# A change to a kernel

A Trainium2 kernel in Tile for eight cores. Each change is traced through the code before it is run; then its result is given, and at the end why.

## The inputs

From the reference program:

~~~python
kernel_name = 'mk_adaln_d1_jaxref_r8_6d157e'
~~~

The reference program's inputs, by name, type and shape, before any split over the cores:

~~~text
L0_attn_x: bfloat16 [2, 1024, 128]
L0_attn_Wk: bfloat16 [128, 128]
L0_attn_Wq: bfloat16 [128, 128]
L0_attn_Wv: bfloat16 [128, 128]
L0_attn_Wo: bfloat16 [128, 128]
L0_attn_bo: bfloat16 [128]
L0_attn_kln_w: bfloat16 [8]
L0_attn_kln_b: bfloat16 [8]
L0_attn_qln_w: bfloat16 [8]
L0_attn_qln_b: bfloat16 [8]
L0_ffn_router_w: bfloat16 [128, 8]
L0_ffn_w1: bfloat16 [8, 128, 512]
L0_ffn_b1: bfloat16 [8, 512]
L0_ffn_w2: bfloat16 [8, 512, 128]
L0_ffn_b2: bfloat16 [8, 128]
L0_c: bfloat16 [2, 128]
L0_wmod: bfloat16 [128, 768]
~~~

## The kernel

This version passes the check below.

~~~python
import numpy as np
import ml_dtypes
import concourse.bass as bass
import concourse.tile as tile
from concourse import mybir
from concourse.kernels.custom_comms.mesh import tile_mesh_allgather_device
F32 = mybir.dt.float32
BF = mybir.dt.bfloat16
U32 = mybir.dt.uint32
ACT = mybir.ActivationFunctionType
OP = mybir.AluOpType
AX = mybir.AxisListType
ENG = mybir.EngineType
GROUPS = [list(range(8))]
P = 128
EPS = 1e-5
ACT_EXPERTS = ((5, 7), (0, 2, 4, 6))
def input_shard_spec():
    return {
        "L0_attn_x": ("core_a", None, None),
        "L0_c": ("core_a", None),
    }
def _const_table():
    p = np.arange(P)
    ident = np.eye(P)
    cen = ident - (p[:, None] // 8 == p[None, :] // 8) / 8.0
    blk8 = (p[:, None] // 8 == p[None, :] // 8) / 8.0
    strict = (p[:, None] < p[None, :]) * 1.0
    hm = (p[:, None] // 8 == np.arange(16)[None, :]) * 1.0
    io = np.broadcast_to(np.arange(8.0)[None, :], (P, 8))
    sel = np.array([[0.0 if q % 8 in s else 1.0 for s in ACT_EXPERTS] for q in p])
    return np.concatenate([ident, cen, blk8, strict, hm, io, sel], 1).astype(ml_dtypes.bfloat16)
def _core_table():
    out = np.zeros((8, P, P + 24))
    k = np.arange(P)
    m = np.arange(32)
    for pid in range(8):
        b, j = pid // 4, pid % 4
        out[pid, :32, :P] = np.where(k[None, :] <= 4 * m[:, None] + j, 0.0, -1.0e30)
        for r in range(8):
            rb, rj = r // 4, r % 4
            out[pid, :, P + r] = rb == b
            out[pid, :, P + 8 + r] = rb == b and rj <= j
            out[pid, :, P + 16 + r] = rb < b
    return out.astype(ml_dtypes.bfloat16)
def kernel(tc: tile.TileContext, ins: dict, outs: list) -> None:
    nc = tc.nc
    x = ins["L0_attn_x"]
    out = outs[0]
    pid = nc.partition_id()
    j = pid % 4
    ctab = nc.inline_tensor(_const_table(), name="ctab")
    ptab = nc.inline_tensor(_core_table(), name="ptab")
    with (
        tc.tile_pool(name="cst", bufs=1) as cst,
        tc.tile_pool(name="wk", bufs=2) as wk,
        tc.tile_pool(name="pp", bufs=4) as pp,
        tc.tile_pool(name="sc", bufs=2, space=bass.MemoryType.PSUM) as scp,
        tc.tile_pool(name="nd", bufs=1, space=bass.MemoryType.PSUM) as ndp,
        tc.tile_pool(name="mm", bufs=3, space=bass.MemoryType.PSUM) as mmp,
    ):
        xa = cst.tile([P, 8, P], BF, name="xa")
        x3 = x[0].rearrange("(k p) d -> p k d", p=P)
        cT = cst.tile([P, 1], BF, name="cT")
        ct = cst.tile([P, 4 * P + 26], BF, name="ct")
        wmod = cst.tile([P, 6 * P], BF, name="wmod")
        wkq = cst.tile([P, 2, P], BF, name="wkq")
        wv = cst.tile([P, P], BF, name="wv")
        nc.sync.dma_start(xa[:, 0:2, :], x3[:, 0:2, :])
        nc.scalar.dma_start(xa[:, 2:4, :], x3[:, 2:4, :])
        nc.scalar.dma_start(cT[:], ins["L0_c"][:, :].rearrange("a d -> d a"))
        nc.sync.dma_start(ct[:], ctab[:, :])
        nc.sync.dma_start(wmod[:, 0 : 2 * P], ins["L0_wmod"][:, 0 : 2 * P])
        nc.sync.dma_start(wkq[:, 0, :], ins["L0_attn_Wk"][:, :])
        nc.sync.dma_start(wkq[:, 1, :], ins["L0_attn_Wq"][:, :])
        nc.sync.dma_start(xa[:, 4:8, :], x3[:, 4:8, :])
        nc.sync.dma_start(wv[:], ins["L0_attn_Wv"][:, :])
        nc.sync.dma_start(wmod[:, 2 * P : 6 * P], ins["L0_wmod"][:, 2 * P : 6 * P])
        ident = ct[:, 0:P]
        cen = ct[:, P : 2 * P]
        blk8 = ct[:, 2 * P : 3 * P]
        strict = ct[:, 3 * P : 4 * P]
        hmask = ct[:, 4 * P : 4 * P + 16]
        eidx = ct[:, 4 * P + 16 : 4 * P + 24]
        esel = ct[:, 4 * P + 24 : 4 * P + 26]
        lnw = cst.tile([P, 4], BF, name="lnw")
        for i, n in enumerate(["L0_attn_kln_w", "L0_attn_qln_w", "L0_attn_qln_b"]):
            src = ins[n][:]
            nc.gpsimd.dma_start(
                lnw[:, i : i + 1],
                bass.AP(tensor=src.tensor, offset=src.offset, ap=[[0, 16], [1, 8], [1, 1]]),
            )
        pt = cst.tile([P, P + 24], BF, name="pt")
        nc.sync.dma_start(pt[:], ptab[bass.ds(pid, 1), :, :].rearrange("a p f -> (a p) f"))
        cmask = pt[:, 0:P]
        wo = cst.tile([P, P], BF, name="wo")
        nc.sync.dma_start(wo[:], ins["L0_attn_Wo"][:, :])
        bo = cst.tile([P, P], BF, name="bo")
        nc.sync.dma_start(bo[:], ins["L0_attn_bo"][:].partition_broadcast(P))
        xq = cst.tile([P, 2, P], BF, name="xq")
        nc.sync.dma_start(
            xq[:].unsqueeze(2),
            x[0].rearrange("(q p j) d -> p q j d", q=2, j=4)[:, :, bass.ds(j, 1), :],
        )
        rw = cst.tile([P, 8], BF, name="rw")
        nc.sync.dma_start(rw[:], ins["L0_ffn_router_w"][:, :])
        b1n = cst.tile([P, 512], BF, name="b1n")
        nc.gpsimd.memset(b1n[:], 0.0)
        nc.sync.dma_start(b1n[0:8, :], ins["L0_ffn_b1"][:, :])
        b2t = cst.tile([P, P], BF, name="b2t")
        nc.gpsimd.memset(b2t[:], 0.0)
        nc.sync.dma_start(b2t[0:8, :], ins["L0_ffn_b2"][:, :])
        w1 = cst.tile([P, 8, 512], BF, name="w1")
        w2 = cst.tile([P, 8, 4, P], BF, name="w2")
        for e in range(0, 8, 2):
            nc.sync.dma_start(w1[:, e : e + 2, :], ins["L0_ffn_w1"][e : e + 2].rearrange("e d f -> d e f"))
            nc.sync.dma_start(
                w2[:, e : e + 2], ins["L0_ffn_w2"][e : e + 2].rearrange("e (p t) d -> p e t d", t=4)
            )
        w1v = w1[:].rearrange("p e (f t) -> p e t f", t=4)
        order = tc.manual_schedule(engines={ENG.PE, ENG.Activation, ENG.DVE, ENG.Pool})
        order.__enter__()
        nc.scalar.preload_act_table_set("natural_log_exp_and_others")
        wz = cst.tile([P, P], BF, name="wz")
        nc.vector.memset(wz[:], 0.0)
        def warm(k):
            wp = mmp.tile([P, P], F32, tag="mm", name="wp")
            for _ in range(4 * k):
                nc.tensor.matmul(wp[:], wz[:], wz[:], start=True, stop=True)
        epsc = cst.tile([P, 1], F32, name="epsc")
        nc.vector.memset(epsc[:], EPS)
        nhalf = cst.tile([P, 1], F32, name="nhalf")
        nc.vector.memset(nhalf[:], -0.5)
        c01 = cst.tile([P, 2, 2], F32, name="c01")
        nc.vector.memset(c01[:, :, 0:1], 0.0)
        nc.vector.memset(c01[:, :, 1:2], 1.0)
        vx = cst.tile([P, 8, 16, 9], BF, name="vx")
        nc.vector.memset(vx[:, :, :, 8:9], 1.0)
        pbd = cst.tile([P, 3, 2, 8, P], BF, name="pbd")
        for i in range(3):
            nc.vector.memset(pbd[:, i, :, :, 0 : 32 * (i + 1)], 0.0)
        ones = cst.tile([P, P], BF, name="ones")
        nc.gpsimd.memset(ones[:], 1.0)
        hmx = cst.tile([P, 16, P], BF, name="hmx")
        for hh in range(2):
            nc.gpsimd.tensor_copy(
                hmx[:, 8 * hh : 8 * hh + 8], hmask[:, 8 * hh : 8 * hh + 8].unsqueeze(2).to_broadcast([P, 8, P])
            )
        qsc = cst.tile([P, 2], F32, name="qsc")
        kws = wk.tile([P, 1], F32, name="kws")
        nc.gpsimd.tensor_scalar(kws[:], lnw[:, 0:1], 8.0 ** -0.5, None, OP.mult)
        nc.gpsimd.tensor_tensor(qsc[:], lnw[:, 1:3], kws[:].to_broadcast([P, 2]), OP.mult)
        kone = cst.tile([P, 1], F32, name="kone")
        nc.gpsimd.memset(kone[:], 0.0)
        bnd = wk.tile([P, 2], F32, name="bnd")
        bt = cst.tile([P, 1], BF, name="bt")
        flag = cst.tile([P, 1], mybir.dt.int32, name="flag")
        nc.gpsimd.tensor_tensor(bnd[:], qsc[:], qsc[:], OP.mult)
        nc.gpsimd.tensor_scalar(bnd[:, 0:1], bnd[:, 0:1], 8.0, None, OP.mult)
        nc.gpsimd.tensor_tensor(bt[:], bnd[:, 0:1], bnd[:, 1:2], OP.add)
        es = cst.tile([P, 2], F32, name="es")
        idf = cst.tile([P, P], F32, name="idf")
        nc.gpsimd.tensor_copy(es[:], esel)
        nc.gpsimd.tensor_copy(idf[:], ident)
        st = wk.tile([P, 8, 6], F32, name="st")
        mv = wk.tile([P, 8, 2], F32, name="mv")
        rs = wk.tile([P, 8], F32, name="rs")
        xn = cst.tile([P, 8, P], BF, name="xn")
        hT = cst.tile([P, 8, P], BF, name="hT")
        def ln_stats(hf):
            for kt in range(4 * hf, 4 * hf + 4):
                nc.vector.bn_stats(st[:, kt, :], xa[:, kt, :])
            for kt in range(4 * hf, 4 * hf + 4):
                nc.vector.bn_aggr(mv[:, kt, :], st[:, kt, :])
        def ln_rs(hf):
            ks = slice(4 * hf, 4 * hf + 4)
            nc.scalar.activation(rs[:, ks], mv[:, ks, 1], ACT.Ln, bias=epsc[:])
            nc.scalar.activation(rs[:, ks], rs[:, ks], ACT.Exp, scale=-0.5)
        def ln_xn(eng, kt):
            eng.tensor_scalar(
                xn[:, kt, :], xa[:, kt, :], mv[:, kt, 0:1], rs[:, kt : kt + 1], OP.subtract, OP.mult
            )
        def ln_tp(kt, tp):
            nc.tensor.transpose(tp[:, kt % 4, :], xn[:, kt, :], ident)
        def ln_h(k0, k1, tp):
            nc.vector.tensor_scalar(
                hT[:, k0:k1, :], tp[:, k0 % 4 : k0 % 4 + k1 - k0, :], mc[:, 1:2], mc[:, 0:1], OP.mult, OP.add
            )
        se = wk.tile([P, 1], F32, name="se")
        sil = cst.tile([P, 1], BF, name="sil")
        mc = cst.tile([P, 4], F32, name="mc")
        def modulation(g):
            modc = mmp.tile([P, 2], F32, tag="mm", name="modc")
            for n in range(2):
                i = 3 * g + n
                nc.tensor.matmul(modc[:, n : n + 1], wmod[:, i * P : (i + 1) * P], sil[:], start=True, stop=True)
            nc.vector.tensor_tensor(mc[:, 2 * g : 2 * g + 2], modc[:], c01[:, 0, :], OP.add)
        gg = cst.tile([P, 2, P], F32, name="gg")
        wog = cst.tile([P, P], BF, name="wog")
        xqg = cst.tile([P, 2, P], F32, name="xqg")
        silb = cst.tile([P, P], BF, name="silb")
        grow = []
        def gates_mm():
            grow.append(mmp.tile([P, 2, P], F32, tag="mm", name="modr"))
            for g in range(2):
                nc.tensor.matmul(
                    grow[0][:, g, :], silb[:], wmod[:, (2 + 3 * g) * P : (3 + 3 * g) * P], start=True, stop=True
                )
        def gates():
            h = wk.tile([P, 2, P], F32, name="h")
            ab = wk.tile([P, 2, P], F32, name="ab")
            nc.vector.tensor_scalar(h[:], grow[0][:], 0.0, 0.5, OP.is_ge, OP.subtract)
            nc.vector.scalar_tensor_tensor(ab[:], h[:], 4.0, grow[0][:], OP.mult, OP.mult)
            nc.vector.scalar_tensor_tensor(gg[:], ab[:], 0.5, h[:], OP.max, OP.mult)
            nc.gpsimd.tensor_tensor(wog[:], wo[:], gg[:, 0, :], OP.mult)
            bog = wk.tile([P, P], F32, name="bog")
            nc.gpsimd.tensor_tensor(bog[:], bo[:], gg[:, 0, :], OP.mult)
            for qt in range(2):
                nc.gpsimd.tensor_tensor(xqg[:, qt, :], xq[:, qt, :], bog[:], OP.add)
        wT = cst.tile([P, 2, P], BF, name="wT")
        wc = cst.tile([P, 2, P], BF, name="wc")
        kT = cst.tile([P, 8, P], BF, name="kT")
        qp = cst.tile([P, 2, P], BF, name="qp")
        qm = cst.tile([P, 2, 16, P], BF, name="qm")
        hTj = hT[:].rearrange("p k (m j) -> p k m j", j=4)
        class KProj:
            def __init__(self, k0, k1, pool, tag):
                self.k0, self.k1, self.n = k0, k1, (k1 - k0) * P
                self.pool, self.tag = pool, tag
            def mm(self):
                self.pt = self.pool.tile([P, 2, self.n], F32, tag=self.tag, name="kps")
                self.ps, self.vs = self.pt[:, 0, :], self.pt[:, 1, :]
                nc.tensor.matmul(
                    self.ps[:],
                    wc[:, 0, :],
                    hT[:, self.k0 : self.k1, :].rearrange("p a b -> p (a b)"),
                    start=True,
                    stop=True,
                )
            def sq(self):
                self.sqt = wk.tile([P, self.n], BF, tag="sq", name="sq")
                nc.scalar.activation(self.sqt[:], self.ps[:], ACT.Square)
            def var(self):
                nc.tensor.matmul(self.vs[:], blk8, self.sqt[:], start=True, stop=True)
            def ln(self):
                self.rk = wk.tile([P, self.n], F32, tag="rk", name="rk")
                nc.scalar.activation(self.rk[:], self.vs[:], ACT.Ln, bias=epsc[:])
            def exp(self):
                nc.scalar.activation(self.rk[:], self.rk[:], ACT.Exp, scale=-0.5)
            def mul(self):
                nc.vector.tensor_tensor(
                    kT[:, self.k0 : self.k1, :].rearrange("p a b -> p (a b)"), self.ps[:], self.rk[:], OP.mult
                )
        class QProj(KProj):
            def __init__(self, qt):
                KProj.__init__(self, 0, 1, mmp, "mm")
                self.qt = qt
            def mm(self):
                self.pt = mmp.tile([P, 2, P], F32, tag="mm", name="qps")
                self.ps, self.vs = self.pt[:, 0, :], self.pt[:, 1, :]
                nc.tensor.matmul(
                    self.ps[:].rearrange("p (a b c) -> p a b c", b=32, c=1),
                    wc[:, 1, :],
                    hTj[:, 4 * self.qt : 4 * self.qt + 4, :, bass.ds(j, 1)],
                    start=True,
                    stop=True,
                )
            def mul(self):
                self.qh = wk.tile([P, P], F32, name="qh")
                nc.vector.tensor_tensor(self.qh[:], self.ps[:], self.rk[:], OP.mult)
            def aff(self):
                nc.vector.tensor_scalar(qp[:, self.qt, :], self.qh[:], qsc[:, 0:1], qsc[:, 1:2], OP.mult, OP.add)
        def mask_q(qt, h0, h1, eng=nc.vector):
            eng.tensor_tensor(
                qm[:, qt, h0:h1, :],
                qp[:, qt, :].unsqueeze(1).to_broadcast([P, h1 - h0, P]),
                hmx[:, h0:h1, :],
                OP.mult,
            )
        class VProj:
            def __init__(self, hf):
                self.hf = hf
            def mm(self):
                pool, tag = (scp, "sc") if self.hf == 0 else (mmp, "mm")
                self.ps = pool.tile([P, 4, P], F32, tag=tag, name="vps")
                for kt in range(4):
                    nc.tensor.matmul(self.ps[:, kt, :], hT[:, 4 * self.hf + kt, :], wv[:], start=True, stop=True)
            def ev(self, act):
                k = 4 * self.hf
                o = vx[:, k : k + 4, :, 0:8].rearrange("p k h i -> p (k h) i")
                i = self.ps[:].rearrange("p k (h i) -> p (k h) i", i=8)
                if act:
                    nc.scalar.activation(o, i, ACT.Copy)
                else:
                    nc.vector.tensor_copy(o, i)
        nd = ndp.tile([P, 2, 16, 9], F32, name="nd")
        units = [(qt, hh, kt) for qt in range(2) for hh in range(2) for kt in range(4 * qt + 4)]
        spt = {}
        ppt = {}
        def scores(u, c):
            qt, hh, kt = units[u]
            m0 = max(0, 32 * (kt - 4 * qt))
            if u == 0:
                spt[u, c] = mmp.tile([P, 4, P], F32, tag="mm", name="s0")[:]
            elif c == 0:
                s = scp.tile([P, 8, P], F32, tag="sc", name="s")
                spt[u, 0], spt[u, 1] = s[:, 0:4], s[:, 4:8]
                spt[u] = s
            nc.tensor.matmul(
                spt[u, c][:, :, m0:P],
                kT[:, kt, :],
                qm[:, qt, 8 * hh + 4 * c : 8 * hh + 4 * c + 4, m0:P],
                start=True,
                stop=kt < 4 * qt,
                skip_group_check=True,
            )
            if kt >= 4 * qt:
                nc.tensor.matmul(
                    spt[u, c][:, :, m0 : m0 + 32],
                    cmask,
                    ident[:, 0:32].unsqueeze(1).to_broadcast([P, 4, 32]),
                    start=False,
                    stop=True,
                    skip_group_check=True,
                )
        def expo(u):
            qt, hh, kt = units[u]
            i = kt - 4 * qt
            m0 = max(0, 32 * i)
            if i <= 0:
                pb = pp.tile([P, 8, P], BF, tag="pb", name="pb")[:]
            else:
                pb = pbd[:, i - 1, hh]
            if u == 0:
                for c in range(2):
                    nc.scalar.activation(pb[:, 4 * c : 4 * c + 4, :], spt[u, c], ACT.Exp)
            else:
                nc.scalar.activation(pb[:, :, m0:P], spt.pop(u)[:, :, m0:P], ACT.Exp)
            ppt[u] = pb
        def av(u):
            qt, hh, kt = units[u]
            pb = ppt.pop(u)
            for h in range(8):
                nc.tensor.matmul(
                    nd[:, qt, 8 * hh + h, :],
                    pb[:, h, :],
                    vx[:, kt, 8 * hh + h, :],
                    start=(hh, kt, h) == (0, 0, 0),
                    stop=(hh, kt, h) == (1, 4 * qt + 3, 7),
                    skip_group_check=True,
                )
        x1 = cst.tile([P, 2, P], F32, name="x1")
        h2T = cst.tile([P, 2, P], BF, name="h2T")
        em32 = cst.tile([P, 2, 8], F32, name="em32")
        emp = cst.tile([P, 2, P], BF, name="emp")
        nc.gpsimd.memset(emp[:], 0.0)
        gk = cst.tile([P, 2], F32, name="gk")
        acc = cst.tile([P, 2, P], F32, name="acc")
        class Post:
            def __init__(self, qt):
                self.qt = qt
            def norm(self):
                rd = wk.tile([P, 16], F32, name="rd")
                nc.vector.reciprocal(rd[:], nd[:, self.qt, :, 8])
                self.o = wk.tile([P, 16, 8], BF, name="o")
                nc.vector.tensor_tensor(
                    self.o[:], nd[:, self.qt, :, 0:8], rd[:].unsqueeze(2).to_broadcast([P, 16, 8]), OP.mult
                )
            def tr(self):
                otp = mmp.tile([P, P], BF, tag="mm", name="otp")
                nc.tensor.transpose(otp[:], self.o[:].rearrange("p h i -> p (h i)"), ident)
                self.oT = wk.tile([P, P], BF, name="oT")
                nc.vector.tensor_copy(self.oT[:], otp[:])
            def wo(self):
                op = mmp.tile([P, P], F32, tag="mm", name="op")
                nc.tensor.matmul(op[:], self.oT[:], wog[:], start=True, stop=True)
                xr = x1[:, self.qt, :]
                nc.vector.tensor_tensor(xr, op[:], xqg[:, self.qt, :], OP.add)
                s2 = wk.tile([P, 6], F32, name="s2")
                self.m2 = wk.tile([P, 2], F32, name="m2")
                nc.vector.bn_stats(s2[:], xr)
                nc.vector.bn_aggr(self.m2[:], s2[:])
            def ln(self):
                self.r2 = wk.tile([P, 1], F32, name="r2")
                if self.qt == 0:
                    nc.gpsimd.tensor_scalar(self.r2[:], self.m2[:, 1:2], EPS, None, OP.add)
                    nc.gpsimd.tensor_tensor(self.r2[:], self.r2[:], nhalf[:], OP.pow)
                else:
                    nc.scalar.activation(self.r2[:], self.m2[:, 1:2], ACT.Ln, bias=epsc[:])
                    nc.scalar.activation(self.r2[:], self.r2[:], ACT.Exp, scale=-0.5)
            def hn(self):
                self.h = wk.tile([P, P], BF, name="hn")
                nc.vector.tensor_scalar(
                    self.h[:], x1[:, self.qt, :], self.m2[:, 0:1], self.r2[:], OP.subtract, OP.mult
                )
            def tr2(self):
                tp = mmp.tile([P, P], BF, tag="mm", name="tp2")
                nc.tensor.transpose(tp[:], self.h[:], ident)
                nc.vector.tensor_scalar(h2T[:, self.qt, :], tp[:], mc[:, 3:4], mc[:, 2:3], OP.mult, OP.add)
        class Route:
            def __init__(self, qt):
                self.qt = qt
            def mm(self):
                self.lg = mmp.tile([P, 8], F32, tag="mm", name="lg")
                nc.tensor.matmul(self.lg[:], h2T[:, self.qt, :], rw[:], start=True, stop=True)
            def pick(self):
                qt = self.qt
                self.mx = wk.tile([P, 8], F32, name="mx")
                nc.vector.max(self.mx[:], self.lg[:])
                ix = wk.tile([P, 8], U32, name="ix")
                nc.vector.max_index(ix[:], self.mx[:], self.lg[:])
                ixf = wk.tile([P, 1], F32, name="ixf")
                nc.vector.tensor_copy(ixf[:], ix[:, 0:1])
                nc.vector.tensor_scalar(emp[:, qt, 0:8], eidx, ixf[:], None, OP.is_equal)
                nc.gpsimd.tensor_copy(em32[:, qt, :], emp[:, qt, 0:8])
                self.nmx = wk.tile([P, 1], F32, name="nmx")
                nc.gpsimd.tensor_scalar(self.nmx[:], self.mx[:, 0:1], -1.0, None, OP.mult)
            def gate(self):
                ex = wk.tile([P, 8], F32, name="ex")
                sm = wk.tile([P, 1], F32, name="sm")
                nc.scalar.activation(ex[:], self.lg[:], ACT.Exp, bias=self.nmx[:], accum_out=sm[:])
                nc.vector.reciprocal(gk[:, self.qt : self.qt + 1], sm[:])
            def bias(self):
                etp = mmp.tile([P, P], BF, tag="mm", name="etp")
                nc.tensor.transpose(etp[:], emp[:, self.qt, :], ident)
                self.eT = wk.tile([P, P], BF, name="eT")
                nc.vector.tensor_copy(self.eT[:], etp[:])
            def bias2(self):
                yb = mmp.tile([P, P], F32, tag="mm", name="yb")
                nc.tensor.matmul(yb[:], self.eT[:], cb[:, self.qt, :], start=True, stop=True)
                nc.scalar.activation(acc[:, self.qt, :], yb[:], ACT.Copy)
        rk_in = cst.tile([P, 8, P], BF, name="rk_in")
        rk_row = cst.tile([P, 8, P], BF, name="rk_row")
        rk_all = cst.tile([P, 8, P], BF, name="rk_all")
        def rank_weights():
            def bc(k):
                return pt[:, P + 8 * k : P + 8 * k + 8].unsqueeze(2).to_broadcast([P, 8, P])
            on, ii = (t.unsqueeze(1).to_broadcast([P, 8, P]) for t in (strict, ident))
            nc.gpsimd.tensor_tensor(rk_in[:], on, bc(0), OP.mult)
            nc.gpsimd.tensor_tensor(rk_all[:], ii, bc(1), OP.mult)
            nc.gpsimd.tensor_tensor(rk_in[:], rk_in[:], rk_all[:], OP.add)
            nc.gpsimd.tensor_copy(rk_row[:], bc(0))
            nc.gpsimd.tensor_copy(rk_all[:], bc(2))
        b1t = cst.tile([P, 8, 4], BF, name="b1t")
        b1f = cst.tile([P, 8, 4], F32, name="b1f")
        nb1 = cst.tile([P, 8, 4], F32, name="nb1")
        cb = cst.tile([P, 2, P], BF, name="cb")
        bsb = cst.tile([P, P], F32, name="bsb")
        nc.gpsimd.memset(bsb[:], 0.0)
        def bias_in():
            btp0 = mmp.tile([P, 4, P], BF, tag="mm", name="btp0")
            for t in range(4):
                nc.tensor.transpose(btp0[:, t, :], b1n[:].rearrange("e (f t) -> e t f", t=4)[:, t, :], ident)
            nc.vector.tensor_copy(b1t[:].rearrange("p e t -> p t e"), btp0[:, :, 0:8])
            nc.gpsimd.tensor_scalar(nb1[:], b1t[:], -1.0, None, OP.mult)
            nc.gpsimd.tensor_copy(b1f[:], b1t[:])
        def bias_mid(k):
            bps = mmp.tile([P, 2], F32, tag="mm", name="bps")
            for e in (2 * k, 2 * k + 1):
                for f in range(4):
                    nc.tensor.matmul(
                        bps[:, e % 2 : e % 2 + 1], w2[:, e, f, :], b1t[:, e, f : f + 1], start=f == 0, stop=f == 3
                    )
            nc.vector.tensor_copy(bsb[:, 2 * k : 2 * k + 2], bps[:])
        def bias_out():
            btp = mmp.tile([P, P], F32, tag="mm", name="btp")
            nc.tensor.transpose(btp[:], bsb[:], idf[:])
            for qt in range(2):
                nc.vector.scalar_tensor_tensor(cb[:, qt, :], btp[:], es[:, qt : qt + 1], b2t[:], OP.mult, OP.add)
        hps, yps, hpp = {}, {}, {}
        def moe_up(qt, e):
            pool, tag = (mmp, "mm") if (qt == 0 and e < 5) or (qt == 1 and e == 2) else (scp, "sc")
            hp = pool.tile([P, 4, P], F32, tag=tag, name="hp")
            h1 = wk.tile([P, 4, P], BF, name="h1", bufs=4)
            for f in range(4):
                nc.tensor.matmul(hp[:, f, :], w1v[:, e, f, :], h2T[:, qt, :], start=True, stop=True)
            hpp[qt, e] = hp, h1
        def moe_relu(qt, e):
            act = e in ACT_EXPERTS[qt]
            hp, h1 = hpp.pop((qt, e))
            if act:
                for f in range(4):
                    nc.scalar.activation(h1[:, f, :], hp[:, f, :], ACT.Relu, bias=b1f[:, e, f : f + 1])
            else:
                nc.vector.tensor_tensor(
                    h1[:], hp[:], nb1[:, e, :].unsqueeze(2).to_broadcast([P, 4, P]), OP.max
                )
            hps[qt, e] = h1
        def moe_down(qt, e):
            h1 = hps.pop((qt, e))
            yp = mmp.tile([P, P], F32, tag="mm", name="yp")
            for f in range(4):
                nc.tensor.matmul(yp[:], h1[:, f, :], w2[:, e, f, :], start=f == 0, stop=f == 3)
            yps[qt, e] = yp
        def moe_acc(qt, e):
            nc.vector.scalar_tensor_tensor(
                acc[:, qt, :], yps.pop((qt, e))[:], em32[:, qt, e : e + 1], acc[:, qt, :], OP.mult, OP.add
            )
        q0, q1 = QProj(0), QProj(1)
        ka, kb = KProj(0, 2, mmp, "mm"), KProj(2, 4, scp, "sc")
        kc, kd = KProj(4, 6, mmp, "mm"), KProj(6, 8, mmp, "mm")
        v0, v1 = VProj(0), VProj(1)
        warm(8)
        nc.scalar.activation(se[:], cT[:], ACT.Exp, scale=-1.0)
        ln_stats(0)
        ln_rs(0)
        nc.vector.tensor_scalar(se[:], se[:], 1.0, None, OP.add)
        nc.vector.reciprocal(se[:], se[:])
        nc.vector.tensor_tensor(sil[:], se[:], cT[:], OP.mult)
        ln_xn(nc.vector, 0)
        modulation(0)
        wtp = scp.tile([P, 2, P], BF, tag="sc", name="wtp")
        for a in range(2):
            nc.tensor.transpose(wtp[:, a, :], wkq[:, a, :], ident)
        nc.scalar.activation(wT[:], wtp[:], ACT.Copy)
        tpa = mmp.tile([P, 4, P], BF, tag="mm", name="tpa")
        tpb = mmp.tile([P, 4, P], BF, tag="mm", name="tpb")
        warm(1)
        ln_tp(0, tpa)
        ln_xn(nc.vector, 1)
        ln_tp(1, tpa)
        ln_xn(nc.vector, 2)
        wcp = scp.tile([P, 2, P], F32, tag="sc", name="wcp")
        for a in range(2):
            nc.tensor.matmul(wcp[:, a, :], wT[:, a, :], cen, start=True, stop=True)
        nc.scalar.activation(wc[:], wcp[:], ACT.Copy)
        ln_tp(2, tpb)
        ln_h(0, 2, tpa)
        ln_xn(nc.vector, 3)
        warm(1)
        ln_tp(3, tpb)
        ln_h(2, 4, tpb)
        nc.vector.tensor_copy(silb[:], sil[:].to_broadcast([P, P]))
        warm(1)
        ka.mm()
        q0.mm()
        kb.mm()
        v0.mm()
        ka.sq()
        q0.sq()
        ka.var()
        q0.var()
        warm(5)
        ln_stats(1)
        bps_ = mmp.tile([P, 1], F32, tag="mm", name="bps_")
        nc.tensor.matmul(bps_[:], blk8, bt[:], start=True, stop=True)
        nc.vector.tensor_scalar(flag[:], bps_[:], 27.0, None, OP.is_ge)
        fv = nc.values_load(flag[0:1, 0:1], engines=[ENG.PE, ENG.DVE, ENG.Pool, ENG.Activation], min_val=0, max_val=1)
        v0.ev(False)
        ka.ln()
        q0.ln()
        ka.exp()
        q0.exp()
        nc.scalar.activation(rs[:, 4:8], mv[:, 4:8, 1], ACT.Ln, bias=epsc[:])
        kb.sq()
        nc.scalar.activation(rs[:, 4:8], rs[:, 4:8], ACT.Exp, scale=-0.5)
        kb.var()
        warm(2)
        ka.mul()
        q0.mul()
        ln_xn(nc.vector, 4)
        q0.aff()
        ln_xn(nc.vector, 5)
        mask_q(0, 0, 4)
        mask_q(0, 4, 8)
        mask_q(0, 8, 16, nc.gpsimd)
        kb.ln()
        kb.exp()
        with tc.If(fv > 0):
            zz = mmp.tile([P, P], F32, tag="mm", name="zz")
            nc.tensor.matmul(zz[:], blk8, blk8, start=True, stop=True)
            nc.vector.tensor_copy(kone[:], zz[:, 0:1])
            nc.scalar.activation(kone[:], kone[:], ACT.Copy)
            nc.gpsimd.memset(kone[:], 1.0)
        scores(0, 0)
        scores(0, 1)
        kb.mul()
        ln_xn(nc.vector, 6)
        ln_xn(nc.vector, 7)
        scores(1, 0)
        scores(1, 1)
        tp1 = mmp.tile([P, 4, P], BF, tag="mm", name="tp1")
        for kt in range(4, 8):
            ln_tp(kt, tp1)
        ln_h(4, 8, tp1)
        p0, p1, r0, r1 = Post(0), Post(1), Route(0), Route(1)
        todo = {
            0: [],
            1: [q1.mm],
            2: [q1.sq, q1.var],
            3: [q1.ln, q1.exp, q1.mul, q1.aff, gates_mm],
            4: [lambda: mask_q(1, 0, 8), gates, v1.mm, lambda: modulation(1)],
            5: [lambda: v1.ev(False), kc.mm, bias_in],
            6: [kc.sq, lambda: mask_q(1, 8, 16, nc.gpsimd), kd.mm],
            7: [kc.var, lambda: bias_mid(0)],
            8: [kc.ln, kc.exp, kc.mul, kd.sq, p0.norm],
            9: [kd.var, p0.tr, lambda: bias_mid(1)],
            10: [kd.ln, kd.exp, kd.mul, p0.wo, p0.ln, lambda: bias_mid(2)],
            11: [p0.hn, lambda: bias_mid(3)],
            12: [p0.tr2, bias_out],
            13: [r0.mm, r0.pick, rank_weights],
            15: [r0.bias],
            16: [r0.gate],
            17: [r0.bias2],
        }
        up = lambda e: [lambda: moe_up(0, e), lambda: moe_relu(0, e)]
        dn = lambda e: [lambda: moe_down(0, e), lambda: moe_acc(0, e)]
        for u, fs in {
            13: up(0), 14: up(1), 16: [lambda: moe_down(0, 0)] + up(2), 17: [lambda: moe_acc(0, 0)] + dn(1) + up(3),
            18: dn(2), 19: dn(3) + up(4), 21: dn(4),
        }.items():
            todo.setdefault(u, []).extend(fs)
        n = len(units)
        for u in range(n):
            if u >= 1 and u + 1 < n:
                scores(u + 1, 0)
                scores(u + 1, 1)
            expo(u)
            if u >= 1:
                av(u - 1)
            for f in todo.get(u, []):
                f()
        moe_up(0, 5)
        av(n - 1)
        moe_relu(0, 5)
        p1.norm()
        moe_up(0, 6)
        p1.tr()
        moe_relu(0, 6)
        p1.wo()
        p1.ln()
        moe_up(0, 7)
        moe_relu(0, 7)
        moe_down(0, 5)
        moe_acc(0, 5)
        moe_down(0, 6)
        p1.hn()
        p1.tr2()
        moe_acc(0, 6)
        moe_down(0, 7)
        r1.mm()
        moe_up(1, 0)
        moe_up(1, 1)
        moe_up(1, 2)
        r1.pick()
        moe_relu(1, 0)
        r1.gate()
        moe_relu(1, 1)
        eall = cst.tile([P, 8, 2, 8], BF, name="eall")
        tile_mesh_allgather_device(tc, eall[:], emp[:, :, 0:8], "R p q e -> S p R q e", replica_groups=GROUPS)
        yq = cst.tile([P, 2, P], BF, name="yq")
        yall = cst.tile([P, 2, 8, P], BF, name="yall")
        ov = out.rearrange("b (q p j) d -> q p b (j d)", q=2, j=4)
        ranks = []
        g2 = wk.tile([P, 2], F32, name="g2")
        def rank_mm():
            pps = mmp.tile([P, 2, 8], F32, tag="mm", name="pps")
            ranks.append(pps)
            mm = [(pps[:], rk_in[:, r, :], eall[:, r]) for r in range(8)]
            mm += [
                (pps[:], rk_all[:, r, :], eall[:, r, i : i + 1, :].to_broadcast([P, 2, 8]))
                for r in range(4)
                for i in range(2)
            ]
            mm += [(pps[:, 1, :], rk_row[:, r, :], eall[:, r, 0, :]) for r in range(8)]
            for i, (o, w, v) in enumerate(mm):
                nc.tensor.matmul(o, w, v, start=i == 0, stop=i == len(mm) - 1, skip_group_check=True)
        def keep(q):
            pj = wk.tile([P, 8], F32, name="pj")
            pos = wk.tile([P, 1], F32, name="pos")
            nc.vector.scalar_tensor_tensor(
                pj[:], ranks[0][:, q, :], 1.0, em32[:, q, :], OP.mult, OP.mult, accum_out=pos[:]
            )
            nc.vector.tensor_scalar(g2[:, q : q + 1], pos[:], 256.5, gk[:, q : q + 1], OP.is_le, OP.mult)
        def finish(q):
            yt = wk.tile([P, P], F32, name="yt")
            if q == 0:
                nc.gpsimd.tensor_scalar(yt[:], acc[:, q, :], g2[:, q : q + 1], None, OP.mult)
                nc.gpsimd.tensor_tensor(yt[:], yt[:], gg[:, 1, :], OP.mult)
                nc.gpsimd.tensor_tensor(yq[:, q, :], yt[:], x1[:, q, :], OP.add)
            else:
                nc.vector.scalar_tensor_tensor(yt[:], acc[:, q, :], g2[:, q : q + 1], gg[:, 1, :], OP.mult, OP.mult)
                nc.vector.tensor_tensor(yq[:, q, :], yt[:], x1[:, q, :], OP.add)
            tile_mesh_allgather_device(tc, yall[:, q], yq[:, q, :], "R p f -> S p R f", replica_groups=GROUPS)
            nc.sync.dma_start(ov[q], yall[:, q].rearrange("p (b j) d -> p b (j d)", b=2))
        moe_acc(0, 7)
        moe_down(1, 0)
        r1.bias()
        moe_relu(1, 2)
        moe_up(1, 3)
        moe_relu(1, 3)
        moe_down(1, 1)
        r1.bias2()
        moe_up(1, 4)
        moe_acc(1, 0)
        moe_relu(1, 4)
        moe_acc(1, 1)
        moe_down(1, 2)
        moe_up(1, 5)
        moe_relu(1, 5)
        moe_acc(1, 2)
        moe_down(1, 3)
        moe_up(1, 6)
        moe_relu(1, 6)
        moe_acc(1, 3)
        rank_mm()
        moe_down(1, 4)
        moe_up(1, 7)
        moe_relu(1, 7)
        keep(0)
        keep(1)
        finish(0)
        moe_acc(1, 4)
        moe_down(1, 5)
        moe_acc(1, 5)
        moe_down(1, 6)
        moe_acc(1, 6)
        moe_down(1, 7)
        moe_acc(1, 7)
        finish(1)
        order.__exit__(None, None, None)
~~~

## The check

Each version is built for the chip and then run in the instruction-level simulator with its race detector on. The run must end, and the outputs must be finite and agree with the reference within bounds. A version can fail by a data race, a semaphore race, a deadlock, NaN or inf, wrong values, a read of memory that it has not written, or a refusal by the build. The simulator fills memory that was never written with NaN and refuses most reads of bytes that still belong to an earlier tile. Tile gives a tile its slot at its first write; tiles of one tag take their slots in the order in which the code first writes them, while other ready work may be reordered; a deadlock over slots is found when the kernel is built. The race detector takes semaphore waits and drains, with what follows from them, as order. Queue order serves between TensorE's matmuls and transposes, except in the row-tile case below; on another engine it does not order a compute instruction's write after an earlier compute instruction's read, whatever the distance. It also counts as data races, when nothing orders them, two engines on one PSUM bank and 32-partition quadrant, reads included; two matmuls from different row tiles of one tiling mode into one bank and quadrant; and two Pool instructions in which different Q7 cores both read or both write the same 16 partitions, the cores being counted from each operand's start partition. A wait on an engine's compute instruction covers its earlier compute instructions. Most reads of SBUF or PSUM bytes last written under another tensor's name are refused, padding included.

## Change 1, to the kernel above

~~~diff
--- before.py
+++ after.py
@@ -36,7 +36,7 @@
     m = np.arange(32)
     for pid in range(8):
         b, j = pid // 4, pid % 4
-        out[pid, :32, :P] = np.where(k[None, :] <= 4 * m[:, None] + j, 0.0, -1.0e30)
+        out[pid, :, :P] = np.tile(np.where(k[None, :] <= 4 * m[:, None] + j, 0.0, -1.0e30), (4, 1))
         for r in range(8):
             rb, rj = r // 4, r % 4
             out[pid, :, P + r] = rb == b
@@ -142,22 +142,28 @@
         ones = cst.tile([P, P], BF, name="ones")
         nc.gpsimd.memset(ones[:], 1.0)
         hmx = cst.tile([P, 16, P], BF, name="hmx")
-        for hh in range(2):
+        def head_masks(hh):
             nc.gpsimd.tensor_copy(
                 hmx[:, 8 * hh : 8 * hh + 8], hmask[:, 8 * hh : 8 * hh + 8].unsqueeze(2).to_broadcast([P, 8, P])
             )
+        head_masks(0)
         qsc = cst.tile([P, 2], F32, name="qsc")
         kws = wk.tile([P, 1], F32, name="kws")
         nc.gpsimd.tensor_scalar(kws[:], lnw[:, 0:1], 8.0 ** -0.5, None, OP.mult)
         nc.gpsimd.tensor_tensor(qsc[:], lnw[:, 1:3], kws[:].to_broadcast([P, 2]), OP.mult)
         kone = cst.tile([P, 1], F32, name="kone")
-        nc.gpsimd.memset(kone[:], 0.0)
         bnd = wk.tile([P, 2], F32, name="bnd")
         bt = cst.tile([P, 1], BF, name="bt")
         flag = cst.tile([P, 1], mybir.dt.int32, name="flag")
         nc.gpsimd.tensor_tensor(bnd[:], qsc[:], qsc[:], OP.mult)
         nc.gpsimd.tensor_scalar(bnd[:, 0:1], bnd[:, 0:1], 8.0, None, OP.mult)
         nc.gpsimd.tensor_tensor(bt[:], bnd[:, 0:1], bnd[:, 1:2], OP.add)
+        shq = cst.tile([P, 2, P], F32, name="shq")
+        nc.gpsimd.memset(kone[:], 0.0)
+        nc.gpsimd.tensor_copy(
+            shq[:].rearrange("p a b -> p (a b)"), qsc[:, 1:2].to_broadcast([P, 2 * P])
+        )
+        head_masks(1)
         es = cst.tile([P, 2], F32, name="es")
         idf = cst.tile([P, P], F32, name="idf")
         nc.gpsimd.tensor_copy(es[:], esel)
@@ -251,6 +257,9 @@
                 nc.vector.tensor_tensor(
                     kT[:, self.k0 : self.k1, :].rearrange("p a b -> p (a b)"), self.ps[:], self.rk[:], OP.mult
                 )
+            def plus(self):
+                kk = kT[:, self.k0 : self.k1, :]
+                nc.vector.tensor_scalar(kk, kk, kone[:], None, OP.add)
         class QProj(KProj):
             def __init__(self, qt):
                 KProj.__init__(self, 0, 1, mmp, "mm")
@@ -269,7 +278,9 @@
                 self.qh = wk.tile([P, P], F32, name="qh")
                 nc.vector.tensor_tensor(self.qh[:], self.ps[:], self.rk[:], OP.mult)
             def aff(self):
-                nc.vector.tensor_scalar(qp[:, self.qt, :], self.qh[:], qsc[:, 0:1], qsc[:, 1:2], OP.mult, OP.add)
+                nc.vector.scalar_tensor_tensor(
+                    qp[:, self.qt, :], self.qh[:], qsc[:, 0:1], shq[:, self.qt, :], OP.mult, OP.add
+                )
         def mask_q(qt, h0, h1, eng=nc.vector):
             eng.tensor_tensor(
                 qm[:, qt, h0:h1, :],
@@ -496,6 +507,74 @@
             nc.vector.scalar_tensor_tensor(
                 acc[:, qt, :], yps.pop((qt, e))[:], em32[:, qt, e : e + 1], acc[:, qt, :], OP.mult, OP.add
             )
+        def shift_scores():
+            va = wk.tile([P, 4], F32, name="va")
+            nc.vector.tensor_scalar(va[:], mv[:, 4:8, 1], EPS, None, OP.add)
+            nc.gpsimd.tensor_tensor(rs[:, 4:8], va[:], nhalf[:].to_broadcast([P, 4]), OP.pow)
+            tps = mmp.tile([P, 4, P], BF, tag="mm", name="tps")
+            for kt in range(4, 8):
+                ln_xn(nc.vector, kt)
+                ln_tp(kt, tps)
+            ln_h(4, 8, tps)
+            def normed(w, rhs, n, o):
+                t = mmp.tile([P, 2, n], F32, tag="mm", name="nps")
+                a = wk.tile([P, n], F32, tag="nra", name="nra")
+                b = wk.tile([P, n], BF, tag="nrb", name="nrb")
+                v = wk.tile([P, n], F32, tag="nrv", name="nrv")
+                ps = t[:, 0, :]
+                nc.tensor.matmul(
+                    ps if n == 2 * P else ps.rearrange("p (a b c) -> p a b c", b=32, c=1), w, rhs, start=True, stop=True
+                )
+                nc.vector.tensor_copy(a[:], ps)
+                nc.vector.tensor_tensor(b[:], a[:], a[:], OP.mult)
+                nc.tensor.matmul(t[:, 1, :], blk8, b[:], start=True, stop=True)
+                nc.vector.tensor_scalar(v[:], t[:, 1, :], EPS, None, OP.add)
+                nc.gpsimd.tensor_tensor(v[:], v[:], nhalf[:].to_broadcast([P, n]), OP.pow)
+                nc.vector.tensor_tensor(o, a[:], v[:], OP.mult)
+            for k in range(0, 8, 2):
+                kr = slice(k, k + 2)
+                normed(
+                    wc[:, 0, :],
+                    hT[:, kr, :].rearrange("p a b -> p (a b)"),
+                    2 * P,
+                    kT[:, kr, :].rearrange("p a b -> p (a b)"),
+                )
+            mtab = wk.tile([P, 4, P], BF, name="mtab")
+            nid = wk.tile([P, P], BF, name="nid")
+            nc.vector.memset(mtab[:], 0.0)
+            for i in range(4):
+                r = slice(32 * i, 32 * i + 32)
+                if i:
+                    nc.vector.memset(mtab[0 : 32 * i, i, :], -1.0e30)
+                nc.vector.tensor_copy(mtab[r, i, :], cmask[r, :])
+            nc.vector.tensor_scalar(nid[:], ident, -0.125, None, OP.mult)
+            for qt in range(2):
+                qn = wk.tile([P, P], F32, name="qn")
+                normed(wc[:, 1, :], hTj[:, 4 * qt : 4 * qt + 4, :, bass.ds(j, 1)], P, qn[:])
+                nc.vector.tensor_scalar(qp[:, qt, :], qn[:], qsc[:, 0:1], qsc[:, 1:2], OP.mult, OP.add)
+                mask_q(qt, 0, 16)
+                mx = wk.tile([P, 2, 16], F32, name="mxs")
+                for h in range(16):
+                    for c in range(qt + 1):
+                        t = mmp.tile([P, 4, P], F32, tag="mm", name="sps")
+                        nc.tensor.matmul(
+                            t[:], qm[:, qt, h, :], kT[:, 4 * c : 4 * c + 4, :], start=True, stop=c < qt
+                        )
+                        if c == qt:
+                            nc.tensor.matmul(t[:], ident, mtab[:], start=False, stop=True)
+                        nc.vector.tensor_reduce(
+                            mx[:, c, h : h + 1], t[:].rearrange("p a b -> p (a b)"), AX.X, OP.max
+                        )
+                if qt:
+                    nc.vector.tensor_tensor(mx[:, 0, :], mx[:, 0, :], mx[:, 1, :], OP.max)
+                mxx = wk.tile([P, 16, 8], BF, name="mxx")
+                nc.vector.tensor_copy(mxx[:], mx[:, 0, :].unsqueeze(2).to_broadcast([P, 16, 8]))
+                t = mmp.tile([P, P], F32, tag="mm", name="shp")
+                nc.tensor.matmul(t[:], cen, qp[:, qt, :], start=True, stop=False)
+                nc.tensor.matmul(t[:], mxx[:].rearrange("p h i -> p (h i)"), nid[:], start=False, stop=True)
+                nc.vector.tensor_tensor(t[:], t[:], qp[:, qt, :], OP.subtract)
+                nc.vector.tensor_tensor(shq[:, qt, :], shq[:, qt, :], t[:], OP.add)
+            nc.vector.memset(kone[:], 1.0)
         q0, q1 = QProj(0), QProj(1)
         ka, kb = KProj(0, 2, mmp, "mm"), KProj(2, 4, scp, "sc")
         kc, kd = KProj(4, 6, mmp, "mm"), KProj(6, 8, mmp, "mm")
@@ -530,8 +609,11 @@
         warm(1)
         ln_tp(3, tpb)
         ln_h(2, 4, tpb)
-        nc.vector.tensor_copy(silb[:], sil[:].to_broadcast([P, P]))
         warm(1)
+        bps_ = mmp.tile([P, 1], F32, tag="mm", name="bps_")
+        nc.tensor.matmul(bps_[:], blk8, bt[:], start=True, stop=True)
+        nc.vector.tensor_scalar(flag[:], bps_[:], -1.0, None, OP.is_ge)
+        fv = nc.values_load(flag[0:1, 0:1], engines=[ENG.PE, ENG.DVE, ENG.Pool], min_val=0, max_val=1)
         ka.mm()
         q0.mm()
         kb.mm()
@@ -540,13 +622,10 @@
         q0.sq()
         ka.var()
         q0.var()
-        warm(5)
         ln_stats(1)
-        bps_ = mmp.tile([P, 1], F32, tag="mm", name="bps_")
-        nc.tensor.matmul(bps_[:], blk8, bt[:], start=True, stop=True)
-        nc.vector.tensor_scalar(flag[:], bps_[:], 27.0, None, OP.is_ge)
-        fv = nc.values_load(flag[0:1, 0:1], engines=[ENG.PE, ENG.DVE, ENG.Pool, ENG.Activation], min_val=0, max_val=1)
-        v0.ev(False)
+        with tc.If(fv > 0):
+            shift_scores()
+        warm(4)
         ka.ln()
         q0.ln()
         ka.exp()
@@ -558,23 +637,21 @@
         warm(2)
         ka.mul()
         q0.mul()
+        ka.plus()
+        q0.aff()
         ln_xn(nc.vector, 4)
-        q0.aff()
         ln_xn(nc.vector, 5)
         mask_q(0, 0, 4)
         mask_q(0, 4, 8)
         mask_q(0, 8, 16, nc.gpsimd)
         kb.ln()
         kb.exp()
-        with tc.If(fv > 0):
-            zz = mmp.tile([P, P], F32, tag="mm", name="zz")
-            nc.tensor.matmul(zz[:], blk8, blk8, start=True, stop=True)
-            nc.vector.tensor_copy(kone[:], zz[:, 0:1])
-            nc.scalar.activation(kone[:], kone[:], ACT.Copy)
-            nc.gpsimd.memset(kone[:], 1.0)
         scores(0, 0)
         scores(0, 1)
         kb.mul()
+        kb.plus()
+        v0.ev(False)
+        nc.vector.tensor_copy(silb[:], sil[:].to_broadcast([P, P]))
         ln_xn(nc.vector, 6)
         ln_xn(nc.vector, 7)
         scores(1, 0)
@@ -593,9 +670,9 @@
             5: [lambda: v1.ev(False), kc.mm, bias_in],
             6: [kc.sq, lambda: mask_q(1, 8, 16, nc.gpsimd), kd.mm],
             7: [kc.var, lambda: bias_mid(0)],
-            8: [kc.ln, kc.exp, kc.mul, kd.sq, p0.norm],
+            8: [kc.ln, kc.exp, kc.mul, kc.plus, kd.sq, p0.norm],
             9: [kd.var, p0.tr, lambda: bias_mid(1)],
-            10: [kd.ln, kd.exp, kd.mul, p0.wo, p0.ln, lambda: bias_mid(2)],
+            10: [kd.ln, kd.exp, kd.mul, kd.plus, p0.wo, p0.ln, lambda: bias_mid(2)],
             11: [p0.hn, lambda: bias_mid(3)],
             12: [p0.tr2, bias_out],
             13: [r0.mm, r0.pick, rank_weights],
~~~

### Trace

1. Hunks in order.
- `_core_table`: the causal block now fills all 128 rows of `pt[:, 0:P]` (four copies of 32).
- Pool setup: `hmx` is filled in two calls, and `shq` [P,2,P] F32 is new, filled from `qsc[:, 1:2]`. The `kone` memset moves.
- `plus`: adds `kone` to `kT` in place. `aff` takes `shq` as its second tensor.
- `shift_scores`: new, on PE, DVE and Pool; tag "mm" tiles `tps`, `nps`, `sps`, `shp`; new `wk` tiles.
- `bps_`, `flag` and `values_load` move before `ka.mm`. The threshold becomes -1.0 and Activation leaves the engine list. The If moves before `ka.ln`, and the old `zz` body goes.
- `v0.ev` and `silb` move behind `kb.plus`. `plus` calls are added after `ka`, `kb`, `kc` and `kd`.

2. Does the filled table spoil `scores`? There `cmask` is lhsT and `ident[:, 0:32]` is the moving operand. Rows 32..127 of that operand are zero, so the new rows contribute -1e30 times 0, a finite zero. Closed.

3. Who writes each new name first? Pool writes all of `shq`, both `qt` halves, from `qsc`, which two earlier Pool instructions made. `kone` gets 0.0 on Pool and 1.0 on DVE in the branch. `hmx` heads 8..15 come from `head_masks(1)`, before any `mask_q`. `mv[:, 4:8]` comes from `ln_stats(1)`, the line before the If. `mc[:, 0:2]` comes from `modulation(0)`. `wc` is evacuated before `ka.mm`. `cmask` comes by DMA into `pt`. All are written under their own names.

4. Which way does the branch go? `bt` is 8w²+b², never negative, so `bps_` >= -1.0 holds and `flag` is 1 on every core. The body always runs, and its arithmetic decides the result.

5. Does the body use an engine without the loaded value? Its instructions are `nc.vector`, `nc.gpsimd` and `nc.tensor`; `mask_q` defaults to vector; `ln_xn` gets vector; `ln_tp` is PE; `ln_h` is vector. No scalar instruction and no DMA is inside. The list `[ENG.PE, ENG.DVE, ENG.Pool]` covers it. ACT later rewrites `rs[:, 4:8]`, which Pool wrote and DVE read inside; that edge crosses the If and falls to Tile's tracking, which produces all semaphores.

6. PSUM budget: `s` is 8*128*4 = 4096 bytes, two banks, times 2 slots is 4. `nd` is 2*16*9*4 = 1152 bytes, one bank. "mm" is 3 banks. The total stays 8. New "mm" tiles: `sps` 4*128*4 = 2048, `nps` 2*256*4 = 2048, `tps` 1024, `shp` 512. None exceeds a bank.

7. Can "mm" starve? `ka.pt` and `q0.pt` are written before the If and read by `ka.mul` and `q0.mul` after it, so two of three slots are held throughout. The third holds `bps_`, freed by the flag write on DVE. Then `tps` takes it, freed by `ln_h(4, 8, tps)`. The first `nps` (k=0) takes it, freed by the `v` read of `t[:, 1, :]`; the middle ones (k=2, 4) and the last (k=6) repeat that. Then the q `nps`, then `sps`: for qt=0 16 tiles, for qt=1 32 tiles, each freed by its `tensor_reduce` before the next is written; then `shp`, freed by the add into `shq`. At no point does the body need two at once, and no releasing reader stands behind a later writer on DVE. Slots come from a free pool, so one free slot suffices. `warm(4)` follows with one slot. No cycle.

8. "sc": `kb.pt` and `v0.ps` hold both slots across the If. PE then reaches `scores(0, ·)`, which use "mm", and `scores(1, 0)`, which needs "sc". The releases are `kb.mul` and then `v0.ev` on DVE. `kb.mul` needs `kb.exp`, which needs `kb.var`, earlier on PE. Unit 2's tile at u=1 takes the slot from `v0.ev`. `s0` takes two "mm" slots after `ka.mul` and `q0.mul`, both earlier on DVE. Closed. `av(0)` reads `vx` at u=1, after `v0.ev`; `gates_mm` reads `silb` at u=3, after its copy.

9. Bank sharing inside `normed`: PE writes `t[:, 0, :]`, DVE copies it, DVE squares the copy, and only then can PE write `t[:, 1, :]`, since that matmul reads `b`. The second start=True clears bits but not data, as the Trainium skill's PSUM page states, and `ps` has already been copied. DVE's write `tensor_tensor(t[:], t[:], qp, subtract)` follows the accumulating matmul through its read of `t`, and it is fp32, the width PSUM requires. Each tensor_tensor has one PSUM input at most. Pool's `pow` operands `va`, `v`, `rs` and `nhalf` are all SBUF.

10. Partition starts: `mtab[r, i, :]` and `cmask[r, :]` both start at 32*i, with i=0..3, so the same quadrant. The memsets on `mtab[0 : 32 * i, i, :]` cover 32, 64 and 96 rows from 0. The Vector page's hang condition needs two SBUF inputs in different quadrants; there are none.

11. Mask meaning: query partition q = 32a+m is token 128(4qt+a)+4m+j, from `hTj[:, 4qt:4qt+4, :, j]`. For i<a `mtab` is 0; for i=a it is `cmask` row m, now present in every quadrant; for i>a it is -1e30. Block i=2: rows 0..63 masked, 64..95 triangular, 96..127 zero. That is causal. Without the first hunk, rows 32.. would be zero here, so the hunk belongs to this use.

12. Maxima: `sps` is `qm.T @ kT`, [query, 512 keys], plus `ident.T @ mtab` when c==qt. For qt=0 only `mx[:, 0, :]` is written and only that is read; for qt=1 both rows are written over h=0..15 before the max. No unwritten word is read.

13. Shift algebra: `cen` gives q - mean(q); `mxx.T @ nid` gives -max/8; subtracting q leaves -mean - max/8, the same value on the 8 rows of a head. Adding it to `shq` makes the final q sum to -max over a head. Keys are centred by `cen` in `wc`, so they sum to about zero, and with 1 added the score becomes k·q - max. One constant per query and head cancels in the `nd` ratio, because the denominator column 8 of `vx` sees the same factor. The largest exponential is near 1, so there is no overflow or zero denominator.

14. Does rounding hurt? `kT` is rounded to bf16, then again after +1, an error near 0.004 on values of order 1, against q' entries of order max/8. Scores move by thousandths, like the existing bf16 rounding of the probabilities. A router tie could flip, but nothing makes that likely.

15. Overwrites afterwards: `ka.mul` then `ka.plus` rewrite `kT[:, 0:2]` before `scores(0, 0)`; `kb.plus` precedes kt=2; `kc.plus` at u=8 precedes `scores(12)` at u=11; `kd.plus` at u=10 precedes `scores(14)` at u=13. Every tile gets exactly one +1, from a freshly written value. `q0.aff` and `q1.aff` read `shq` after the branch, and `qm` is wholly rewritten by later `mask_q` calls. `hT[:, 4:8]` is recomputed to nearly the same values.

16. The argument order `tensor_reduce(out, in, AX.X, OP.max)` has no other instance in the code, and the Trainium skill does not say; it stays a small build risk. New SBUF is about 10 KiB against roughly 102 KiB in use, far from the limit.

17. Weighing: no certain fault was found. The riskiest new access is the chain of `sps` tiles on one spare "mm" slot while `ka` and `q0` stay live; each is closed by its own `tensor_reduce`. Next is ACT's rewrite of `rs[:, 4:8]` across an If it is not part of, which rests on Tile's tracking. The forecast is a pass.

Verdict before the run: it passes the check (chance of passing: 74 in 100).

### Result

The version deadlocked.

~~~text
concourse.bass_interp.DeadlockException: Deadlock detected!
Tile tps_370 (needed by I-366, BassTileConditionalBlock from kernel.py::626) is waiting for a slot of tag 'mm' of pool 'mm' (bufs=3); only 2 of that tag's slots are held (by kps_341, qps_343), but this control-flow block can't start until as many are free as its body uses.
If the tiles on a line above must be live at the same time, raise bufs= for their tag or give some of them another tag.
Core 0, ins I-658, InstMatmult from kernel.py::129 deadlocked waiting for instruction I-366, BassTileConditionalBlock from kernel.py::626 to start in instruction I-658
Core 0, ins I-658, InstMatmult from kernel.py::129 deadlocked waiting for instruction I-652, InstMatmult from kernel.py::573 to start in instruction I-658
Core 0, ins I-659, InstMatmult from kernel.py::129 deadlocked waiting for instruction I-652, InstMatmult from kernel.py::573 to start in instruction I-659
Core 0, ins I-659, InstMatmult from kernel.py::129 deadlocked waiting for instruction I-658, InstMatmult from kernel.py::129 to start in instruction I-659
Core 0, ins I-660, InstMatmult from kernel.py::129 deadlocked waiting for instruction I-659, InstMatmult from kernel.py::129 to start in instruction I-660
Core 0, ins I-662, InstMatmult from kernel.py::129 deadlocked waiting for instruction I-652, InstMatmult from concourse/kerne
~~~

## Trying a fix

Line 626 is the `with tc.If(fv > 0):` that the change put right behind `ln_stats(1)`. There `kps_341` (`ka.pt`) and `qps_343` (`q0.pt`) hold two of the three "mm" slots until `ka.mul` and `q0.mul`, which stand behind the block. Step 7 counted one live body tile at a time; the message says the block starts only with as many slots free as its body uses, likely all three, since it chains `tps`, `nps`, `sps` and `shp`. Line 573, the body's `cen` matmul, and line 129, the matmul in `warm`, merely follow; the last line is cut. PSUM's eight banks are spent, so a repair must start the block with no "mm" tile live. Behind both `mul` calls and before `ka.plus` and `q0.aff` that holds, and `kone` and `shq` still arrive in time.

~~~diff
--- before.py
+++ after.py
@@ -624,6 +624,4 @@
         q0.var()
         ln_stats(1)
-        with tc.If(fv > 0):
-            shift_scores()
         warm(4)
         ka.ln()
@@ -638,4 +636,6 @@
         ka.mul()
         q0.mul()
+        with tc.If(fv > 0):
+            shift_scores()
         ka.plus()
         q0.aff()
~~~

At the new place `ka.pt` and `q0.pt` have had their last reads, so three "mm" slots can be free; `kb.pt` and `v0.ps` sit in "sc", which the body does not use. The body rewrites `kT[:, 0:2]` with nearly the same values before `ka.plus` adds 1, and `qh` keeps its own tag. PSUM stays at eight banks. Left over are the untested `tensor_reduce` form and the rounding of `kT`, which had not run before; a pass is likelier. Chance of passing: 75 in 100.

The patched version passed the check.

The run confirms that the deadlock is gone with the If behind both `mul` calls; it does not show how many slots the body demands, and the patched version was not run on a chip. The patch cures the fault for the check. It gives up the chance for the body to run before `ka.mul` and `q0.mul`. "must start the block with no "mm" tile live" is too strong: the first run shows only that one free slot of three is too few, not that two would be, and `nd`'s bank is unused until `av(0)`.

## Why change 1 failed

Tile schedules everything inside an If as a discrete unit, so its slot demand is weighed at its entry, and `manual_schedule` keeps PE, DVE, Activation and Pool in the written order. A holder whose last reader stands behind the block on one of these engines that the body also uses, as `ka.mul` and `q0.mul` do on DVE, can therefore never release in time. In the first kernel both `mul` calls preceded the If, and its body wrote one 'mm' tile, `zz`.

On a chip. The build stops while the instructions are being ordered, so no program exists and nothing reaches a chip.

The trace in hindsight. Step 7 went wrong. It found that "two of three slots are held throughout", then closed with "Slots come from a free pool, so one free slot suffices". That assumed the body's tiles are placed one by one, each after the last is released. The question to ask was the block's demand at its entry.

Step 17 named this chain as riskiest and repeated the wrong closure.

Step 16's doubt over `tensor_reduce` was unfounded: the patched version keeps the same argument order with `AX.X, OP.max`. Step 14's error of "thousandths" in the scores was never derived; it gives a rounding error per `kT` value but no sum over the eight terms of a head. The patched version keeps that arithmetic and stayed within the check's bounds.

To carry over. When a body with several tiles of one tag moves into a Tile If, compare the slots free at the block's entry with what the whole body uses, and see whether any holder's last reader stands after the block.
